# Expert stage: re-ordered gating, expert picks and bias on the Vector engine, with the matching tensor-engine order and semaphore counts

A Trainium2 kernel in raw Bass, reviewed for correctness before it was run.

## The reference

~~~python
import numpy as np
import jax
import jax.numpy as jnp
def _softmax(x, axis=-1):
    return jax.nn.softmax(x, axis=axis)
def _gelu(x):
    return jax.nn.gelu(x, approximate=True)
def _silu(x):
    return jax.nn.silu(x)
def _sigmoid(x):
    return jax.nn.sigmoid(x)
def _layernorm(x, axis=-1, eps=1e-05):
    m = jnp.mean(x, axis=axis, keepdims=True)
    v = jnp.var(x, axis=axis, keepdims=True)
    return (x - m) / jnp.sqrt(v + eps)
def _scatter_add(tgt, idx, src, axis=0):
    return tgt.at[idx].add(src)
def _segment_sum(src, seg, n):
    return jax.ops.segment_sum(src, seg, n)
kernel_name = 'mk_early_fusion_d2_tok_img1024_r4_7502e7'
def setup_inputs(seed: int=0):
    np.random.seed(seed)
    _w = jnp.asarray
    def _rec_inputs():
        import jax
        import jax.numpy as jnp
        _rk = jax.random.key(seed)
        x = -0.000348323 + 0.999952 * jax.random.normal(jax.random.fold_in(_rk, 1), (32, 3, 224, 224), jnp.float32)
        txt = -0.000563189 + 0.999639 * jax.random.normal(jax.random.fold_in(_rk, 2), (32, 77, 256), jnp.float32)
        return (x, txt)
    x, txt = _rec_inputs()
    def _L0_tok_setup():
        import jax, jax.numpy as jnp
        import numpy as np
        from jax import lax
        PATCH = 16
        key = jax.random.key(seed)
        k1, k2 = jax.random.split(key)
        B, C, IMG, HID = (32, 3, 96, 256)
        inputs = jax.random.normal(k1, (B, C, IMG, IMG), dtype=jnp.float32)
        flat = C * PATCH * PATCH
        W = jax.random.normal(k2, (flat, HID), dtype=jnp.float32) / np.sqrt(flat)
        return {'inputs': inputs, 'W': W}
    _L0_tok_all = _L0_tok_setup()
    _L0_tok_in = {k: v for k, v in _L0_tok_all.items() if k in ('W',)}
    del _L0_tok_all
    def _L0_attn_setup():
        import jax, jax.numpy as jnp
        import numpy as np
        B, S, HID = (2, 512, 256)
        NH, NKV, D = (16, 4, 64)
        SCALE = 1.0 / np.sqrt(D).astype(np.float32)
        SOFTCAP = 30.0
        WINDOW = 256
        NEG = -1e+30
        key = jax.random.key(seed)
        kx, kq, kk, kv, ko = jax.random.split(key, 5)
        std = 0.02
        return {'x': jax.random.normal(kx, (B, S, HID), jnp.float32), 'Wq': jax.random.normal(kq, (NH * D, HID), jnp.float32) * std, 'Wk': jax.random.normal(kk, (NKV * D, HID), jnp.float32) * std, 'Wv': jax.random.normal(kv, (NKV * D, HID), jnp.float32) * std, 'Wo': jax.random.normal(ko, (HID, NH * D), jnp.float32) * std}
    _L0_attn_all = _L0_attn_setup()
    _L0_attn_in = {k: v for k, v in _L0_attn_all.items() if k in ('Wq', 'Wk', 'Wv', 'Wo')}
    del _L0_attn_all
    def _L0_ffn_setup():
        import jax, jax.numpy as jnp
        import numpy as np
        D_MODEL, D_FF, RANK = (256, 1024, 64)
        B, S = (4, 1024)
        key = jax.random.key(seed)
        ks = jax.random.split(key, 7)
        return {'x': jax.random.normal(ks[0], (B, S, D_MODEL), dtype=jnp.float32), 'U1': jax.random.normal(ks[1], (D_MODEL, RANK), dtype=jnp.float32) * 0.02, 'V1': jax.random.normal(ks[2], (RANK, D_FF), dtype=jnp.float32) * 0.02, 'b1': jnp.zeros((D_FF,), dtype=jnp.float32), 'U2': jax.random.normal(ks[3], (D_FF, RANK), dtype=jnp.float32) * 0.02, 'V2': jax.random.normal(ks[4], (RANK, D_MODEL), dtype=jnp.float32) * 0.02, 'b2': jnp.zeros((D_MODEL,), dtype=jnp.float32)}
    _L0_ffn_all = _L0_ffn_setup()
    _L0_ffn_in = {k: v for k, v in _L0_ffn_all.items() if k in ('U1', 'V1', 'b1', 'U2', 'V2', 'b2')}
    del _L0_ffn_all
    def _L1_attn_setup():
        import math
        import jax, jax.numpy as jnp
        import numpy as np
        D_MODEL = 256
        N_HEADS = 16
        HEAD_DIM = D_MODEL // N_HEADS
        B, L = (2, 512)
        EPS = 1e-05
        def _gammas():
            return jnp.array([1.0 - 2.0 ** (-5 - math.floor(8 * i / N_HEADS)) for i in range(N_HEADS)], dtype=jnp.float32)
        def _decay_mask(seq_len):
            idx = jnp.arange(seq_len)
            diff = idx[:, None] - idx[None, :]
            g = _gammas()[:, None, None]
            pow_ = g ** jnp.maximum(diff, 0).astype(jnp.float32)
            return jnp.where(diff >= 0, pow_, 0.0)
        key = jax.random.key(seed)
        ks = jax.random.split(key, 7)
        s = 1.0 / math.sqrt(D_MODEL)
        x = jax.random.normal(ks[0], (B, L, D_MODEL), dtype=jnp.float32)
        Wq = jax.random.normal(ks[1], (N_HEADS, D_MODEL, HEAD_DIM), dtype=jnp.float32) * s
        Wk = jax.random.normal(ks[2], (N_HEADS, D_MODEL, HEAD_DIM), dtype=jnp.float32) * s
        Wv = jax.random.normal(ks[3], (N_HEADS, D_MODEL, HEAD_DIM), dtype=jnp.float32) * s
        gn_weight = jnp.ones((D_MODEL,), dtype=jnp.float32)
        gn_bias = jnp.zeros((D_MODEL,), dtype=jnp.float32)
        Wout = jax.random.normal(ks[4], (D_MODEL, D_MODEL), dtype=jnp.float32) * s
        return {'x': x, 'Wq': Wq, 'Wk': Wk, 'Wv': Wv, 'gn_weight': gn_weight, 'gn_bias': gn_bias, 'Wout': Wout}
    _L1_attn_all = _L1_attn_setup()
    _L1_attn_in = {k: v for k, v in _L1_attn_all.items() if k in ('Wq', 'Wk', 'Wv', 'gn_weight', 'gn_bias', 'Wout')}
    del _L1_attn_all
    def _L1_ffn_setup():
        import jax, jax.numpy as jnp
        import numpy as np
        B, S, D, E, H, O = (4, 512, 256, 8, 512, 256)
        key = jax.random.key(seed)
        ks = jax.random.split(key, 8)
        sd = 1.0 / np.sqrt(D)
        sh = 1.0 / np.sqrt(H)
        return {'x': jax.random.normal(ks[0], (B, S, D), dtype=jnp.float32), 'gate_w': jax.random.uniform(ks[1], (D, E), jnp.float32, -sd, sd), 'gate_b': jax.random.uniform(ks[2], (E,), jnp.float32, -sd, sd), 'expert_w': jax.random.uniform(ks[3], (E, D, H), jnp.float32, -sd, sd), 'expert_b': jax.random.uniform(ks[4], (E, H), jnp.float32, -sd, sd), 'out_w': jax.random.uniform(ks[5], (H, O), jnp.float32, -sh, sh), 'out_b': jax.random.uniform(ks[6], (O,), jnp.float32, -sh, sh)}
    _L1_ffn_all = _L1_ffn_setup()
    _L1_ffn_in = {k: v for k, v in _L1_ffn_all.items() if k in ('gate_w', 'gate_b', 'expert_w', 'expert_b', 'out_w', 'out_b')}
    del _L1_ffn_all
    return {'x': x, 'txt': txt, 'L0_tok_W': _L0_tok_in['W'], 'L0_attn_Wq': _L0_attn_in['Wq'], 'L0_attn_Wk': _L0_attn_in['Wk'], 'L0_attn_Wv': _L0_attn_in['Wv'], 'L0_attn_Wo': _L0_attn_in['Wo'], 'L0_ffn_U1': _L0_ffn_in['U1'], 'L0_ffn_V1': _L0_ffn_in['V1'], 'L0_ffn_b1': _L0_ffn_in['b1'], 'L0_ffn_U2': _L0_ffn_in['U2'], 'L0_ffn_V2': _L0_ffn_in['V2'], 'L0_ffn_b2': _L0_ffn_in['b2'], 'L1_attn_Wq': _L1_attn_in['Wq'], 'L1_attn_Wk': _L1_attn_in['Wk'], 'L1_attn_Wv': _L1_attn_in['Wv'], 'L1_attn_gn_weight': _L1_attn_in['gn_weight'], 'L1_attn_gn_bias': _L1_attn_in['gn_bias'], 'L1_attn_Wout': _L1_attn_in['Wout'], 'L1_ffn_gate_w': _L1_ffn_in['gate_w'], 'L1_ffn_gate_b': _L1_ffn_in['gate_b'], 'L1_ffn_expert_w': _L1_ffn_in['expert_w'], 'L1_ffn_expert_b': _L1_ffn_in['expert_b'], 'L1_ffn_out_w': _L1_ffn_in['out_w'], 'L1_ffn_out_b': _L1_ffn_in['out_b']}
def reference(x, txt, L0_tok_W, L0_attn_Wq, L0_attn_Wk, L0_attn_Wv, L0_attn_Wo, L0_ffn_U1, L0_ffn_V1, L0_ffn_b1, L0_ffn_U2, L0_ffn_V2, L0_ffn_b2, L1_attn_Wq, L1_attn_Wk, L1_attn_Wv, L1_attn_gn_weight, L1_attn_gn_bias, L1_attn_Wout, L1_ffn_gate_w, L1_ffn_gate_b, L1_ffn_expert_w, L1_ffn_expert_b, L1_ffn_out_w, L1_ffn_out_b):
    import jax
    import jax.numpy as jnp
    def _L0_tok_ref(inputs, W):
        import jax, jax.numpy as jnp
        import numpy as np
        from jax import lax
        PATCH = 16
        B, C, H, Wimg = inputs.shape
        patches = lax.conv_general_dilated_patches(inputs, filter_shape=[PATCH, PATCH], window_strides=[PATCH, PATCH], padding='VALID', dimension_numbers=('NCHW', 'HWIO', 'NCHW'))
        patches = patches.reshape(B, -1, C * PATCH * PATCH)
        return jnp.einsum('bnf,fh->bnh', patches, W)
    def _L0_attn_ref(x, Wq, Wk, Wv, Wo):
        import jax, jax.numpy as jnp
        import numpy as np
        B, S, HID = (2, 512, 256)
        NH, NKV, D = (16, 4, 64)
        SCALE = 1.0 / np.sqrt(D).astype(np.float32)
        SOFTCAP = 30.0
        WINDOW = 256
        NEG = -1e+30
        b, s, _ = x.shape
        n_rep = NH // NKV
        q = (x @ Wq.T).reshape(b, s, NH, D)
        k = (x @ Wk.T).reshape(b, s, NKV, D)
        v = (x @ Wv.T).reshape(b, s, NKV, D)
        k = jnp.repeat(k, n_rep, axis=2)
        v = jnp.repeat(v, n_rep, axis=2)
        scores = jnp.einsum('bqhd,bkhd->bhqk', q, k) * SCALE
        scores = SOFTCAP * jnp.tanh(scores / SOFTCAP)
        i = jnp.arange(s)[:, None]
        j = jnp.arange(s)[None, :]
        mask = (j <= i) & (j > i - WINDOW)
        scores = jnp.where(mask, scores, NEG)
        p = jax.nn.softmax(scores, axis=-1)
        o = jnp.einsum('bhqk,bkhd->bqhd', p, v).reshape(b, s, NH * D)
        return o @ Wo.T
    def _L0_ffn_ref(x, U1, V1, b1, U2, V2, b2):
        import jax, jax.numpy as jnp
        import numpy as np
        D_MODEL, D_FF, RANK = (256, 1024, 64)
        B, S = (4, 1024)
        P = jnp.einsum('bsd,dr->bsr', x, U1)
        H = jax.nn.gelu(jnp.einsum('bsr,rf->bsf', P, V1) + b1)
        Q = jnp.einsum('bsf,fr->bsr', H, U2)
        return jnp.einsum('bsr,rd->bsd', Q, V2) + b2
    def _L1_attn_ref(x, Wq, Wk, Wv, gn_weight, gn_bias, Wout):
        import math
        import jax, jax.numpy as jnp
        import numpy as np
        D_MODEL = 256
        N_HEADS = 16
        HEAD_DIM = D_MODEL // N_HEADS
        B, L = (2, 512)
        EPS = 1e-05
        def _gammas():
            return jnp.array([1.0 - 2.0 ** (-5 - math.floor(8 * i / N_HEADS)) for i in range(N_HEADS)], dtype=jnp.float32)
        def _decay_mask(seq_len):
            idx = jnp.arange(seq_len)
            diff = idx[:, None] - idx[None, :]
            g = _gammas()[:, None, None]
            pow_ = g ** jnp.maximum(diff, 0).astype(jnp.float32)
            return jnp.where(diff >= 0, pow_, 0.0)
        Bq, Lq, _ = x.shape
        Q = jnp.einsum('bld,hde->bhle', x, Wq)
        K = jnp.einsum('bld,hde->bhle', x, Wk)
        V = jnp.einsum('bld,hde->bhle', x, Wv)
        Dm = _decay_mask(Lq)
        scores = jnp.einsum('bhle,bhme->bhlm', Q, K) * Dm[None] / math.sqrt(HEAD_DIM)
        out = jnp.einsum('bhlm,bhme->bhle', scores, V)
        combined = out.transpose(0, 2, 1, 3).reshape(Bq, Lq, D_MODEL)
        c = combined.transpose(0, 2, 1).reshape(Bq, N_HEADS, HEAD_DIM, Lq)
        mean = jnp.mean(c, axis=(2, 3), keepdims=True)
        var = jnp.var(c, axis=(2, 3), keepdims=True)
        c = (c - mean) / jnp.sqrt(var + EPS)
        c = c.reshape(Bq, D_MODEL, Lq)
        c = c * gn_weight[None, :, None] + gn_bias[None, :, None]
        combined = c.transpose(0, 2, 1)
        return combined @ Wout
    def _L1_ffn_ref(x, gate_w, gate_b, expert_w, expert_b, out_w, out_b):
        import jax, jax.numpy as jnp
        import numpy as np
        B, S, D, E, H, O = (4, 512, 256, 8, 512, 256)
        Bq, Sq, Dq = x.shape
        xt = x.reshape(-1, Dq)
        logits = xt @ gate_w + gate_b
        idx = jnp.argmax(logits, axis=-1)
        all_out = jnp.einsum('td,edh->teh', xt, expert_w) + expert_b[None]
        onehot = jax.nn.one_hot(idx, expert_w.shape[0], dtype=x.dtype)
        sel = jnp.einsum('te,teh->th', onehot, all_out)
        out = sel @ out_w + out_b
        return out.reshape(Bq, Sq, -1)
    h = _L0_tok_ref(x, L0_tok_W)
    h = jnp.concatenate([h, txt], axis=1)
    h = h + _L0_attn_ref(_layernorm(h, axis=-1), L0_attn_Wq, L0_attn_Wk, L0_attn_Wv, L0_attn_Wo)
    h = h + _L0_ffn_ref(_layernorm(h, axis=-1), L0_ffn_U1, L0_ffn_V1, L0_ffn_b1, L0_ffn_U2, L0_ffn_V2, L0_ffn_b2)
    h = h + _L1_attn_ref(_layernorm(h, axis=-1), L1_attn_Wq, L1_attn_Wk, L1_attn_Wv, L1_attn_gn_weight, L1_attn_gn_bias, L1_attn_Wout)
    h = h + _L1_ffn_ref(_layernorm(h, axis=-1), L1_ffn_gate_w, L1_ffn_gate_b, L1_ffn_expert_w, L1_ffn_expert_b, L1_ffn_out_w, L1_ffn_out_b)
    return h
_drawn_inputs = setup_inputs
def setup_inputs(seed=0):
    import zlib
    import numpy as np
    out = dict(_drawn_inputs(seed))
    spreads = {'L0_ffn_b1': (0.0, 0.295),
     'L0_ffn_b2': (0.0, 0.1),
     'L1_attn_gn_weight': (1.0, 0.2),
     'L1_attn_gn_bias': (0.0, 0.1)}
    factors = {'L0_attn_Wq': 3.107,
     'L0_attn_Wk': 3.008,
     'L0_ffn_U1': 3.608,
     'L0_ffn_V1': 4.07,
     'L1_ffn_expert_b': 3.981,
     'L1_ffn_out_b': 3.209}
    for name, (base, spread) in spreads.items():
        noise = np.random.default_rng([zlib.crc32(name.encode()), seed]).standard_normal(out[name].shape)
        drawn = base * np.exp(spread * noise) if base else spread * noise
        out[name] = jnp.asarray(drawn.astype(out[name].dtype))
    for name, factor in factors.items():
        out[name] = (out[name] * factor).astype(out[name].dtype)
    return out
~~~

## The kernel before

This version passed the check below.

Parts that the change does not touch are left out, as marked.

~~~python
import concourse.bass as bass
import numpy as np
from concourse import mybir
from contextlib import ExitStack
F32 = mybir.dt.float32
F32R = mybir.dt.float32r
U32 = mybir.dt.uint32
ALU = mybir.AluOpType
ACT = mybir.ActivationFunctionType
B, IMG_TOK, TXT_TOK, D = 32, 196, 77, 256
S = IMG_TOK + TXT_TOK
SP = S + 1
P = 128
CH = [(0, 128), (128, 128), (256, S - 256)]
PATCH_F = 768
FK = PATCH_F // P
NH, NKV, HD = 16, 4, 64
CAP = 30.0
D_FF, RANK = 1024, 64
MF = D_FF // P
RP = 8
NE, EH = 8, 512
EPS = 1e-5
TOK_BLOCKS = B * IMG_TOK // P
EB = 7
W0 = 402
TW = S + 1 - 256
def build(nc, xT, txt, consts, w, out):
    ctx = ExitStack()
    with ctx:
        def sb(name, shape, dt=F32):
            return ctx.enter_context(nc.sbuf_tensor(name, shape, dt))
        def sem(name):
            return ctx.enter_context(nc.semaphore(name))
        h_img = nc.dram_tensor("h_img", (B * IMG_TOK, D), F32, kind="Internal").ap()
        moe_dram = nc.dram_tensor("moe_dram", (2, P, 2, NE, D), F32, kind="Internal").ap()
        h_ret = nc.dram_tensor("h_ret", (B * S, D), F32, kind="Internal").ap()
# ... lines 38 to 49 left out
        rwv = halves("rwv", [P, 2, D])
        gate = halves("gate_w", [P, 2, NE])
        b1 = sb("b1", [P, MF])
        u2 = sb("u2", [P, MF, RANK])
# ... lines 54 to 73 left out
        banks = ctx.enter_context(nc.psum_tensor("banks", [P, 8, 512], F32))
        psum = [banks[:, n, :] for n in range(8)]
        S_BANK, O_BANK, D_BANK, Y = psum[0:2], psum[2], psum[3], psum[4:8]
        QKV_BANK = [psum[0], psum[1], Y[0], Y[3]]
# ... lines 78 to 80 left out
        with stage1:
            def sb1(name, shape, dt=F32):
                return stage1.enter_context(nc.sbuf_tensor(name, shape, dt))
# ... lines 84 to 88 left out
            FIRST = ("wtok", "wq", "wk", "wv", "u1", "rwv", "gate_w")
            SECOND = {"wo": "wq", "v1": "wtok", "rwq": "wk", "rwk": "wv"}
# ... lines 91 to 260 left out
        with stage2:
            def sb2(name, shape, dt=F32):
                return stage2.enter_context(nc.sbuf_tensor(name, shape, dt))
            def sem2(name):
                return stage2.enter_context(nc.semaphore(name))
# ... lines 266 to 336 left out
            XT_BANK = {1: 6, 2: 4, 3: 5}
            RV_BANK = (Y[3], Y[0], Y[1])
            def qkv_bank(u):
                return QKV_BANK[u % 4]
            OP_BANK = (Y[1][:, 0:D], Y[2][:, 0:D], psum[2][:, 0:D])
            ZEROED = 10
            RQ_BANK, RK_BANK, RKT_BANK = (Y[3], Y[0]), (Y[1], Y[2]), (Y[2], Y[3])
            RS_AT = {8: (0, 1), 9: (2, 3), 10: (4, 5), 11: (6, 7, 8)}
# ... lines 345 to 800 left out
                        if hh == 1:
                            pe.wait_ge(p_saved, a + 1)
                        for m in range(4 * hh - 4, 4 * hh):
                            if m >= 4:
                                pe.wait_ge(gelu_done, MF * a + m - 3)
                            project(Y[(3 + m) % 4][:, 0:SP], [(w[:, m * P:(m + 1) * P], pt[:, :]) for w in v1]).then_inc(ff_ps, 1)
                    if hh == 4:
                        pe.wait_ge(qf_saved, a + 1)
                        for c, (t, r) in enumerate(CH):
                            mm(Y[c][0:r, 0:D], qf[:, t:t + r], v2[:, :], start=True, stop=True).then_inc(ffo_ps, 1)
                    if hh == 7:
                        for c, (t, r) in enumerate(CH):
                            if c < 2:
                                pe.wait_ge(rq_saved, 4 * a + 2 * c + 2)
                            else:
                                pe.wait_ge(rk_saved, 2 * a + 1)
                            tokens(RV_BANK[c][0:r, 0:D], xt[3], t, r, rwv).then_inc(rv_ps, 1)
                        for c in range(2):
                            if c == 0:
                                pe.wait_ge(rk_saved, 2 * a + 2)
                            else:
                                pe.wait_ge(rv_saved, 3 * a + 1)
                            t, r = CH[c]
                            tokens(RKT_BANK[c][0:r, 0:D], xt[3], t, r, rwk).then_inc(rkt_ps, 1)
                    if hh == 8:
                        pe.wait_ge(rkt_saved, 2 * a + 2)
                        pe.wait_ge(rv_saved, 3 * a + 3)
                        for c in range(2):
                            for m in range(2):
                                n = 2 * c + m
                                last = mm(Y[0][:, n * P:(n + 1) * P], rkt[:, c, m * P:(m + 1) * P], heads_of(c, m), start=True, stop=True)
                        last.then_inc(state_ps, 1)
                    for u in RS_AT.get(hh, ()):
                        if 3 <= u < 7:
                            pe.wait_ge(rs_masked, 9 * a + u - 2)
                        if u == 7:
                            pe.wait_ge(rs_masked, 9 * a + 6)
                        c = u // 4
                        t, r = CH[c]
                        pairs = [pr + 4 * m for pr in range(4) for m in range(2)] if u == 8 else (u % 4, u % 4 + 4)
                        for n, pr in enumerate(pairs):
                            m, q = pr // 4, 32 * (pr % 4)
                            if n in (2, 4, 6):
                                pe.drain()
                            last = mm(RS_BANK(u)[0:r, 2 * r * n:2 * r * (n + 1)].rearrange("p (e q) -> p e q", e=2),
                                      rk[q:q + 32, m, t:t + r], rq[q:q + 32, m, :, t:t + r], start=True, stop=True)
                        last.then_inc(rs_ps, 1)
                    if hh in (10, 11, 12):
                        retained(hh - 10, a)
                    if hh == 13:
                        pe.wait_ge(ct_saved, 3 * a + 3)
                        pe.wait_ge(gn_dve, 12 * a + 6)
                        mm(Y[0][:, 0:4], headavg[:, :], gmv[:, :, :].rearrange("p m s -> p (m s)"), start=True, stop=True)\
                            .then_inc(gn_ps, 1)
                def heads_of(c, m):
                    full = rv[:, c, 4 * m:4 * m + 4, :, :].rearrange("p r e d -> p r (e d)")
                    return bass.AP(full.tensor, full.offset, [list(full.ap[0]), [64, 4], [48, 2], [1, 16]])
                def retained(c, a):
                    t, r = CH[c]
                    if c == 0:
                        pe.wait_ge(state_saved, a + 1)
                    else:
                        pe.wait_ge(ct_saved, 3 * a + c)
                    pe.wait_ge(rs_masked, 9 * a + (4, 8, 9)[c])
                    for m in range(2):
                        o = m * D
                        for cc in range(c):
                            for e in range(2):
                                mm(Y[0][:, o:o + r], state[:, 2 * cc + m, :], rq[:, m, e, t:t + r],
                                   start=(cc == 0 and e == 0), stop=False, skip_group_check=True)
                        for q in range(4):
                            pr = 4 * m + q
                            for e in range(2):
                                last = mm(Y[0][32 * q:32 * q + 32, o:o + r], rv[0:r, c, pr, e, :], rs_sb[c % 2][0:r, q, m, e, 0:r],
                                          start=(c == 0 and e == 0), stop=(e == 1), skip_group_check=True)
                    last.then_inc(rpv_ps, 1)
                pe.wait_ge(zeroed, ZEROED)
                ln_transpose(1, 0)
                turns(pe, turn)
        stage3 = ExitStack()
        with stage3:
            def sb3(name, shape, dt=F32):
                return stage3.enter_context(nc.sbuf_tensor(name, shape, dt))
            def sem3(name):
                return stage3.enter_context(nc.semaphore(name))
            moe_hi = sb3("moe_hi", [P, 2, NE, D], F32R)
            moe_lo = sb3("moe_lo", [P, 2, NE, D], F32R)
            moe_in = sem3("moe_in")
            bias_split = sem3("bias_split")
            eh = sb3("eh", [P, 2, D])
            est = sb3("est", [P, 2, 6])
            emv = sb3("emv", [P, 2, 2])
            eve = sb3("eve", [P, 2])
            ers = sb3("ers", [P, 2])
            exn = sb3("exn", [P, 2, D])
            ext_hi = sb3("ext_hi", [P, 2, 2, P], F32R)
            ext_lo = sb3("ext_lo", [P, 2, 2, P], F32R)
            logit = sb3("logit", [P, 2, NE])
            top = sb3("top", [P, 2, NE])
            topi = sb3("topi", [P, 2, NE], U32)
            topf = sb3("topf", [P, 2])
            hot = sb3("hot", [P, 2, NE])
            hotT = sb3("hotT", [NE, 2, P], F32R)
            bias_hi = sb3("bias_hi", [NE, D], F32R)
            bias_lo = sb3("bias_lo", [NE, D], F32R)
            acc = sb3("acc", [P, 2, D])
            e_in, e_out = ([sem3(f"{n}{k}") for k in range(2)] for n in ("e_in", "e_out"))
            e_mv, e_rs, e_xn = sem3("e_mv"), sem3("e_rs"), sem3("e_xn")
            ext_ps, hi_saved, lo_saved = sem3("ext_ps"), sem3("hi_saved"), sem3("lo_saved")
            logit_ps, gated, hot_done = sem3("logit_ps"), sem3("gated"), sem3("hot_done")
            hot_ps, hot_saved, bias_ps = sem3("hot_ps"), sem3("hot_saved"), sem3("bias_ps")
            expert_ps, acc_step = sem3("expert_ps"), sem3("acc_step")
            block = stage3.enter_context(nc.Block())
            XB, LB, HB, BB, EBK = psum[0], psum[1], psum[2], psum[3], psum[4:8]
            NB = B * S // (2 * P)
            LAST = B * S - 2 * P * NB
            @block.sync
            def _(sp):
                def fetch(n, k, r, reuse):
                    if reuse:
                        sp.wait_ge(acc_step, 9 * (n - 2) + 1)
                    sp.dma_start(eh[0:r, k, :], h_ret[bass.ds(n * P, r), :]).then_inc(e_in[k], 16)
                fetch(0, 0, P, False)
                fetch(1, 1, P, False)
                sp.dma_start(moe_hi[:].bitcast(F32), moe_dram[0]).then_inc(moe_in, 16)
                sp.dma_start(moe_lo[:].bitcast(F32), moe_dram[1]).then_inc(moe_in, 16)
                with sp.Fori(1, NB) as i:
                    for k in range(2):
                        fetch(2 * i + k, k, P, True)
                fetch(2 * NB, 0, LAST, True)
            @block.gpsimd
            def _(pool):
                def rstd(n, k, r):
                    pool.wait_ge(e_mv, n + 1)
                    nc.gpsimd.tensor_tensor(eve[0:r, k:k + 1], emv[0:r, k, 1:2], eps[0:r, 0:1], ALU.add).then_inc(e_rs, 1)
                    pool.wait_ge(e_rs, 2 * n + 1)
                    nc.gpsimd.tensor_tensor(ers[0:r, k:k + 1], eve[0:r, k:k + 1], half[0:r, 0:1], ALU.pow).then_inc(e_rs, 1)
                with pool.Fori(0, NB) as i:
                    for k in range(2):
                        rstd(2 * i + k, k, P)
                rstd(2 * NB, 0, LAST)
            @block.scalar
            def _(act):
                def front(n, k, r):
                    act.wait_ge(ext_ps, n + 1)
                    nc.scalar.activation(ext_hi[:, k, :, 0:r], XB[:, 0:2 * P].rearrange("p (k t) -> p k t", k=2)[:, :, 0:r], ACT.Copy)\
                        .then_inc(hi_saved, 1)
                def mask_out(n, k, r):
                    act.wait_ge(hot_ps, n + 1)
                    nc.scalar.activation(hotT[:, k, 0:r], HB[0:NE, 0:r], ACT.Copy).then_inc(hot_saved, 1)
                def store(n, k, r):
                    act.wait_ge(acc_step, 9 * n + 9)
                    act.dma_start(out[bass.ds(n * P, r), :], acc[0:r, k, :]).then_inc(e_out[k], 16)
                front(0, 0, P)
                with act.Fori(0, NB - 1) as i:
                    for k in range(2):
                        mask_out(2 * i + k, k, P)
                        front(2 * i + k + 1, 1 - k, P)
                        store(2 * i + k, k, P)
                mask_out(2 * NB - 2, 0, P)
                front(2 * NB - 1, 1, P)
                store(2 * NB - 2, 0, P)
                mask_out(2 * NB - 1, 1, P)
                front(2 * NB, 0, LAST)
                store(2 * NB - 1, 1, P)
                mask_out(2 * NB, 0, LAST)
                store(2 * NB, 0, LAST)
                act.wait_ge(e_out[0], (NB + 1) * 16)
                act.wait_ge(e_out[1], NB * 16)
            @block.vector
            def _(dve):
                def stats(p, k, r):
                    dve.wait_ge(e_in[k], 16 * p + 16)
                    nc.vector.bn_stats(est[0:r, k, :], eh[0:r, k, :])
                    dve.drain()
                    nc.vector.bn_aggr(emv[0:r, k, :], est[0:r, k, :]).then_inc(e_mv, 1)
                def normalise(n, k, r):
                    dve.wait_ge(e_rs, 2 * n + 2)
                    nc.vector.tensor_scalar(exn[0:r, k, :], eh[0:r, k, :], emv[0:r, k, 0:1], ers[0:r, k:k + 1],
                                            ALU.subtract, ALU.mult).then_inc(e_xn, 1)
                def split(n, k, r):
                    dve.wait_ge(hi_saved, n + 1)
                    nc.vector.tensor_tensor(ext_lo[:, k, :, 0:r], XB[:, 0:2 * P].rearrange("p (k t) -> p k t", k=2)[:, :, 0:r],
                                            ext_hi[:, k, :, 0:r].bitcast(F32), ALU.subtract).then_inc(lo_saved, 1)
                def gate(n, k, r):
                    dve.wait_ge(logit_ps, n + 1)
                    nc.vector.tensor_tensor(logit[0:r, k, :], LB[0:r, 0:NE], gate_b[0:r, :], ALU.add)
                    dve.drain()
                    nc.vector.max(top[0:r, k, :], logit[0:r, k, :])
                    dve.drain()
                    nc.vector.max_index(topi[0:r, k, :], top[0:r, k, :], logit[0:r, k, :])
                    dve.drain()
                    nc.vector.tensor_copy(topf[0:r, k:k + 1], topi[0:r, k, 0:1])
                    dve.drain()
                    nc.vector.tensor_scalar(hot[0:r, k, :], iota8[0:r, :], topf[0:r, k:k + 1], None, ALU.is_equal).then_inc(hot_done, 1)
                def pick(p, n, k, r, e):
                    if e == 0:
                        if not isinstance(p, int) or p > 0:
                            dve.wait_ge(e_out[k], 16 * p)
                    else:
                        dve.wait_ge(acc_step, 9 * n + e + (e >= 4))
                    dve.wait_ge(expert_ps, 4 * n + e // 2 + 1)
                    nc.vector.scalar_tensor_tensor(out=acc[0:r, k, :], in0=EBK[e // 2][0:r, (e % 2) * D:(e % 2 + 1) * D],
                                                   scalar=hot[0:r, k, e:e + 1], in1=(acc if e else eh)[0:r, k, :],
                                                   op0=ALU.mult, op1=ALU.add).then_inc(acc_step, 1)
                def add_bias(n, k, r):
                    dve.wait_ge(acc_step, 9 * n + 4)
                    dve.wait_ge(bias_ps, n + 1)
                    nc.vector.tensor_tensor(acc[0:r, k, :], BB[0:r, 0:D], acc[0:r, k, :], ALU.add).then_inc(acc_step, 1)
                def step(p, n, k, r, nxt):
                    if nxt:
                        stats(nxt[0], 1 - k, nxt[1])
                    pick(p, n, k, r, 0)
                    pick(p, n, k, r, 1)
                    if nxt:
                        normalise(n + 1, 1 - k, nxt[1])
                    pick(p, n, k, r, 2)
                    pick(p, n, k, r, 3)
                    if nxt:
                        split(n + 1, 1 - k, nxt[1])
                    add_bias(n, k, r)
                    pick(p, n, k, r, 4)
                    pick(p, n, k, r, 5)
                    if nxt:
                        gate(n + 1, 1 - k, nxt[1])
                    pick(p, n, k, r, 6)
                    pick(p, n, k, r, 7)
                nc.vector.tensor_copy(bias_hi[:, :], moe_b[:, :]).then_inc(bias_split, 1)
                dve.wait_ge(bias_split, 1)
                nc.vector.tensor_tensor(bias_lo[:, :], moe_b[:, :], bias_hi[:, :].bitcast(F32), ALU.subtract).then_inc(bias_split, 1)
                stats(0, 0, P)
                normalise(0, 0, P)
                split(0, 0, P)
                gate(0, 0, P)
                step(0, 0, 0, P, (0, P))
                with dve.Fori(1, NB) as p:
                    step(p - 1, 2 * p - 1, 1, P, (p, P))
                    step(p, 2 * p, 0, P, (p, P))
                step(NB - 1, 2 * NB - 1, 1, P, (NB, LAST))
                step(NB, 2 * NB, 0, LAST, None)
            @block.tensor
            def _(pe):
                mm = nc.tensor.matmul
                def turn_x(n, k, r):
                    pe.wait_ge(e_xn, n + 1)
                    for kk in range(2):
                        last = nc.tensor.transpose(XB[:, kk * P:kk * P + r], exn[0:r, k, kk * P:(kk + 1) * P], ident[0:r, 0:r])
                    last.then_inc(ext_ps, 1)
                def logits(n, k, r):
                    pe.wait_ge(hi_saved, n + 1)
                    pe.wait_ge(lo_saved, n + 1)
                    terms = [(x, g, kk) for x in (ext_hi, ext_lo) for g in gate for kk in range(2)]
                    for t, (x, g, kk) in enumerate(terms):
                        last = mm(LB[0:r, 0:NE], x[:, k, kk, 0:r], g[:, kk, :], start=(t == 0), stop=(t == 7))
                    last.then_inc(logit_ps, 1)
                def turn_hot(n, k, r):
                    pe.wait_ge(hot_done, n + 1)
                    nc.tensor.transpose(HB[0:NE, 0:r], hot[0:r, k, :], ident[0:r, 0:r]).then_inc(hot_ps, 1)
                def bias(n, k, r):
                    pe.wait_ge(hot_saved, n + 1)
                    if not isinstance(n, int) or n > 0:
                        pe.wait_ge(acc_step, 9 * (n - 1) + 5)
                    mm(BB[0:r, 0:D], hotT[:, k, 0:r], bias_hi[:, :], start=True, stop=False)
                    mm(BB[0:r, 0:D], hotT[:, k, 0:r], bias_lo[:, :], start=False, stop=True).then_inc(bias_ps, 1)
                def experts(n, k, r, q):
                    if not isinstance(n, int) or n > 0:
                        pe.wait_ge(acc_step, 9 * (n - 1) + (2, 4, 7, 9)[q])
                    terms = [(x, g, kk) for x, g in ((ext_hi, moe_hi), (ext_hi, moe_lo), (ext_lo, moe_hi)) for kk in range(2)]
                    for t, (x, g, kk) in enumerate(terms):
                        last = mm(EBK[q][0:r, :], x[:, k, kk, 0:r], g[:, kk, 2 * q:2 * q + 2, :], start=(t == 0), stop=(t == 5))
                    last.then_inc(expert_ps, 1)
                def step(n, k, r, nxt):
                    experts(n, k, r, 0)
                    turn_hot(n, k, r)
                    experts(n, k, r, 1)
                    bias(n, k, r)
                    if nxt:
                        turn_x(n + 1, 1 - k, nxt)
                    experts(n, k, r, 2)
                    if nxt:
                        logits(n + 1, 1 - k, nxt)
                    experts(n, k, r, 3)
                turn_x(0, 0, P)
                logits(0, 0, P)
                pe.wait_ge(moe_in, 32)
                pe.wait_ge(bias_split, 2)
                step(0, 0, P, P)
                with pe.Fori(1, NB) as i:
                    step(2 * i - 1, 1, P, P)
                    step(2 * i, 0, P, P)
                step(2 * NB - 1, 1, P, LAST)
                step(2 * NB, 0, LAST, None)
def kernel(**inputs):
    import numpy as np
    import concourse.bacc as bacc
    from concourse.bass_utils import run_bass_kernel_spmd
    f32 = np.float32
    def tiles(a):
        return a.reshape(-1, P, a.shape[1]).transpose(1, 0, 2)
    g = {n: np.asarray(a) for n, a in inputs.items()}
    x = g["x"].reshape(B, 3, 14, 16, 14, 16).transpose(0, 1, 3, 5, 2, 4).reshape(TOK_BLOCKS, P, FK, P)
    wkT = g["L0_attn_Wk"].T.reshape(D, NKV, 1, HD)
    heads = lambda a: a.transpose(1, 0, 2).reshape(D, D)
    ew = g["L1_ffn_expert_w"]
    weights = {
        "wtok": tiles(g["L0_tok_W"]),
        "wq": tiles(g["L0_attn_Wq"].T), "wk": tiles(np.concatenate([wkT, wkT], 2).reshape(D, 2 * NKV * HD)),
        "wv": tiles(g["L0_attn_Wv"].T), "wo": tiles(g["L0_attn_Wo"].T),
        "u1": tiles(np.concatenate([g["L0_ffn_U1"]] * 2, 1)), "v1": np.concatenate([g["L0_ffn_V1"]] * 2, 0),
        "b1": g["L0_ffn_b1"].reshape(MF, P).T, "u2": tiles(g["L0_ffn_U2"]),
        "v2": np.concatenate([g["L0_ffn_V2"]] * 2, 0), "b2": np.broadcast_to(g["L0_ffn_b2"], (P, D)),
        "rwq": tiles(heads(g["L1_attn_Wq"])), "rwk": tiles(heads(g["L1_attn_Wk"])), "rwv": tiles(heads(g["L1_attn_Wv"])),
        "gnw": g["L1_attn_gn_weight"].reshape(2, P).T, "gnb": g["L1_attn_gn_bias"].reshape(2, P).T,
        "wout": tiles(g["L1_attn_Wout"]), "gate_w": tiles(g["L1_ffn_gate_w"]),
        "gate_b": np.broadcast_to(g["L1_ffn_gate_b"], (P, NE)),
        "ewT": ew.transpose(0, 2, 1).reshape(NE, 4, P, D).transpose(0, 2, 1, 3),
        "ebT": tiles(g["L1_ffn_expert_b"].T), "ow": tiles(g["L1_ffn_out_w"]),
        "ob": np.broadcast_to(g["L1_ffn_out_b"], (NE, D)),
    }
    p, q = np.arange(P)[:, None], np.arange(P)[None, :]
    tri = (q >= p).astype(f32)
    window = (p > np.arange(TW)[None, :]).astype(f32)
    tail = (np.arange(TW)[None, :] >= np.arange(CH[2][1])[:, None]).astype(f32)
    gamma = np.array([1.0 - 2.0 ** (-5 - i // 2) for i in range(NH)])
    chan = np.arange(D)
    power = gamma[chan // 16][:, None] ** np.arange(SP)[None, :]
    parity = (chan // 16 % 2)[:, None, None] == np.arange(2)[None, :, None]
    dec_q = power[:, None, :] * parity / 4.0
    dec_kt = (1.0 / power)[:, 0:2 * P].T.reshape(2, P, D).transpose(1, 0, 2)
    tables = {
        "iota8": np.broadcast_to(np.arange(NE, dtype=f32), (P, NE)), "ident": np.eye(P, dtype=f32),
        "lower": -(p >= 64).astype(f32), "half": np.full((P, 3), -0.5, f32), "eps": np.full((P, 3), EPS, f32),
        "pmask": np.concatenate([tri, np.ones((P, P), f32), window, tri], 1), "tmask": tail, "tri": tri,
        "blockdiag": (p // 16 == q // 16).astype(f32), "headavg": (p // 16 == q // 16).astype(f32) / 16,
        "dec_q": dec_q.reshape(2, P, 2, SP).transpose(1, 0, 2, 3), "dec_k": tiles(1.0 / power), "dec_kt": dec_kt,
    }
    nc = bacc.Bacc("TRN2", target_bir_lowering=False, num_devices=1)
    arrays = {}
    def give(name, a):
        a = np.ascontiguousarray(a)
        arrays[name] = a
        return nc.dram_tensor(name, a.shape, mybir.dt.from_np(a.dtype), kind="ExternalInput").ap()
    xT = give("patches", x.transpose(0, 3, 2, 1))
    txt = give("txt_rows", g["txt"].reshape(B * TXT_TOK, D))
    flat = ("wtok", "wq", "wk", "wv", "wo", "u1", "v1", "rwq", "rwk", "rwv", "gate_w")
    w = {n: give(f"w_{n}", a.reshape(P, -1) if n in flat else a) for n, a in weights.items()}
    consts = {n: give(f"c_{n}", a.astype(f32)) for n, a in tables.items()}
    out = nc.dram_tensor("out_rows", (B * S, D), F32, kind="ExternalOutput").ap()
    build(nc, xT, txt, consts, w, out)
    r = run_bass_kernel_spmd(nc, [arrays], core_ids=[0])
    return np.asarray(r.results[0]["out_rows"]).reshape(B, S, D)
~~~

## The change

The change re-times the two-slot pipeline of the expert stage. Gating for a token block moves from the previous block's step to the start of its own step. On the tensor engine, expert matmul group 1 now issues ahead of the mask transpose, group 2 ahead of the bias, and group 3 ahead of the next block's logits. The bias is now added after the sixth pick instead of the fourth, and the `acc_step` thresholds on both engines are renumbered to match.

~~~diff
--- before.py
+++ after.py
@@ -997,42 +997,40 @@
                     if e == 0:
                         if not isinstance(p, int) or p > 0:
                             dve.wait_ge(e_out[k], 16 * p)
                     else:
-                        dve.wait_ge(acc_step, 9 * n + e + (e >= 4))
+                        dve.wait_ge(acc_step, 9 * n + e + (e >= 6))
                     dve.wait_ge(expert_ps, 4 * n + e // 2 + 1)
                     nc.vector.scalar_tensor_tensor(out=acc[0:r, k, :], in0=EBK[e // 2][0:r, (e % 2) * D:(e % 2 + 1) * D],
                                                    scalar=hot[0:r, k, e:e + 1], in1=(acc if e else eh)[0:r, k, :],
                                                    op0=ALU.mult, op1=ALU.add).then_inc(acc_step, 1)
                 def add_bias(n, k, r):
-                    dve.wait_ge(acc_step, 9 * n + 4)
+                    dve.wait_ge(acc_step, 9 * n + 6)
                     dve.wait_ge(bias_ps, n + 1)
                     nc.vector.tensor_tensor(acc[0:r, k, :], BB[0:r, 0:D], acc[0:r, k, :], ALU.add).then_inc(acc_step, 1)
                 def step(p, n, k, r, nxt):
                     if nxt:
                         stats(nxt[0], 1 - k, nxt[1])
+                    gate(n, k, r)
                     pick(p, n, k, r, 0)
                     pick(p, n, k, r, 1)
                     if nxt:
                         normalise(n + 1, 1 - k, nxt[1])
                     pick(p, n, k, r, 2)
                     pick(p, n, k, r, 3)
+                    pick(p, n, k, r, 4)
+                    pick(p, n, k, r, 5)
                     if nxt:
                         split(n + 1, 1 - k, nxt[1])
                     add_bias(n, k, r)
-                    pick(p, n, k, r, 4)
-                    pick(p, n, k, r, 5)
-                    if nxt:
-                        gate(n + 1, 1 - k, nxt[1])
                     pick(p, n, k, r, 6)
                     pick(p, n, k, r, 7)
                 nc.vector.tensor_copy(bias_hi[:, :], moe_b[:, :]).then_inc(bias_split, 1)
                 dve.wait_ge(bias_split, 1)
                 nc.vector.tensor_tensor(bias_lo[:, :], moe_b[:, :], bias_hi[:, :].bitcast(F32), ALU.subtract).then_inc(bias_split, 1)
                 stats(0, 0, P)
                 normalise(0, 0, P)
                 split(0, 0, P)
-                gate(0, 0, P)
                 step(0, 0, 0, P, (0, P))
                 with dve.Fori(1, NB) as p:
                     step(p - 1, 2 * p - 1, 1, P, (p, P))
                     step(p, 2 * p, 0, P, (p, P))
@@ -1058,29 +1056,29 @@
                     nc.tensor.transpose(HB[0:NE, 0:r], hot[0:r, k, :], ident[0:r, 0:r]).then_inc(hot_ps, 1)
                 def bias(n, k, r):
                     pe.wait_ge(hot_saved, n + 1)
                     if not isinstance(n, int) or n > 0:
-                        pe.wait_ge(acc_step, 9 * (n - 1) + 5)
+                        pe.wait_ge(acc_step, 9 * (n - 1) + 7)
                     mm(BB[0:r, 0:D], hotT[:, k, 0:r], bias_hi[:, :], start=True, stop=False)
                     mm(BB[0:r, 0:D], hotT[:, k, 0:r], bias_lo[:, :], start=False, stop=True).then_inc(bias_ps, 1)
                 def experts(n, k, r, q):
                     if not isinstance(n, int) or n > 0:
-                        pe.wait_ge(acc_step, 9 * (n - 1) + (2, 4, 7, 9)[q])
+                        pe.wait_ge(acc_step, 9 * (n - 1) + (2, 4, 6, 9)[q])
                     terms = [(x, g, kk) for x, g in ((ext_hi, moe_hi), (ext_hi, moe_lo), (ext_lo, moe_hi)) for kk in range(2)]
                     for t, (x, g, kk) in enumerate(terms):
                         last = mm(EBK[q][0:r, :], x[:, k, kk, 0:r], g[:, kk, 2 * q:2 * q + 2, :], start=(t == 0), stop=(t == 5))
                     last.then_inc(expert_ps, 1)
                 def step(n, k, r, nxt):
                     experts(n, k, r, 0)
+                    experts(n, k, r, 1)
                     turn_hot(n, k, r)
-                    experts(n, k, r, 1)
+                    experts(n, k, r, 2)
                     bias(n, k, r)
                     if nxt:
                         turn_x(n + 1, 1 - k, nxt)
-                    experts(n, k, r, 2)
+                    experts(n, k, r, 3)
                     if nxt:
                         logits(n + 1, 1 - k, nxt)
-                    experts(n, k, r, 3)
                 turn_x(0, 0, P)
                 logits(0, 0, P)
                 pe.wait_ge(moe_in, 32)
                 pe.wait_ge(bias_split, 2)
~~~

## The check

The check is the build for the chip, then a run in the instruction-level simulator with its race detector on. The run must end, and the outputs must be finite and agree with the reference within bounds. The ways it can end:

A. it passes
B. a data race: two accesses to the same memory (SBUF, PSUM or DRAM) that nothing orders, a PSUM bank conflict among them
C. a semaphore race: a wait that different increments can meet, or an increment or clear that is not ordered with a wait and can change what the wait sees
D. deadlock or hang: instructions wait on each other for ever, whether the build finds the cycle, the simulator stops, or the run times out
E. NaN or inf turns up in an output or on the way
F. wrong values: finite, but they differ from the reference by more than the check allows
G. a read of memory that was never written or still holds another tile's data, or an access out of bounds
H. the build refuses the kernel: no space, an operand or instruction that the hardware rules do not allow, or a check of the builder such as low-precision accumulation
I. the chip stops the program with an error

## The review, before the run

**Order after the change.** B*S = 8736, so NB = 34 and LAST = 32.
- Vector, step n: stats(n+1), gate(n), picks 0–1, normalise(n+1), picks 2–5, split(n+1), add_bias(n), picks 6–7.
- Tensor, step n: experts 0, experts 1, turn_hot(n), experts 2, bias(n), turn_x(n+1), experts 3, logits(n+1).

**acc_step counts.** Picks 0–5 bring it to 9n+1 … 9n+6, add_bias to 9n+7, picks 6 and 7 to 9n+8 and 9n+9.
- `9 * n + e + (e >= 6)` gives 9n+5 for pick 5, 9n+7 for pick 6 and 9n+8 for pick 7. All are right.
- add_bias waits for 9n+6, which is right.
- Bank release `(2, 4, 6, 9)[q]` matches the picks that last read each EBK bank. `9 * (n - 1) + 7` matches the BB read.
- The fetch threshold 9(n-2)+1 and the store threshold 9n+9 still hold.

**Deadlock.** gate(n) needs logits(n), the last tensor work of step n-1. That needs split(n), which follows pick 5 of n-1. split(n) needs front(n), then turn_x(n), which follows bias(n-1), mask_out(n-1) and turn_hot(n-1). turn_hot(n-1) needs gate(n-1), at the head of vector step n-1. experts(n,3) needs only 9(n-1)+9. No cycle appears, and the final step without `nxt` is consistent.

**PSUM banks.**
- XB: logits waits on `hi_saved` and `lo_saved` before the next turn_x. split waits on `hi_saved`, so the ACT and Vector reads do not overlap.
- LB: turn_hot(n) waits on `hot_done`, after the gate's read and before logits(n+1).
- HB: bias(n) waits on `hot_saved` before the next turn_hot.
- BB and EBK: the thresholds above.

**SBUF slots.** For ext_lo, pick 7 of n-1 waited for all four expert groups before split(n+1) overwrites the slot. For ext_hi and hotT, ACT's earlier store wait orders the reuse. The old reader of exn is ordered through `hi_saved`. For acc, `e_out[k]` is awaited up to 16p.

**Least trusted place: hot between gate and pick 0.** The last gate instruction writes `hot[0:r, k, :]` and increments `hot_done`. The next vector data instruction is now pick 0, which reads `scalar=hot[0:r, k, e:e + 1]`. Between them stand only the `e_out[k]` wait (absent at p = 0) and `dve.wait_ge(expert_ps, 4 * n + e // 2 + 1)`.

At n = 0 that wait is expert_ps ≥ 1, met by experts(0,0). The tensor engine issues that group before turn_hot(0), the only place that waits on `hot_done`. So expert_ps ≥ 1 says nothing about the gate. The same holds for every n: expert_ps ≥ 4n+1 depends on logits(n) and acc_step of n-1, never on gate(n). The vector stream neither waits on `hot_done` nor drains here.

The old order covered this. gate(n+1) was followed by picks 6 and 7 of n, where pick 7 waits on pick 6's increment. Then came stats, which contains `dve.drain()`. Now stats precedes gate(n), so its drain is on the wrong side. Pick 1 and later are ordered by waiting for pick 0's acc_step.

Program order does not excuse it. The Trainium skill's VectorE page reports a per-partition scalar operand produced by the immediately preceding Vector instruction being read stale when no semaphore lies between. The kernel itself drains between every dependent pair in gate, including `topf` into the `is_equal` scalar. A detector that makes those drains necessary should report this read-after-write at the first step.

**Other points.** Shapes, dtypes and allocations are unchanged. Moving the bias in the sum changes only fp32 rounding. Each semaphore keeps a single producer stream.

Chances: A 9%, B 85%, C 1%, D 2%, E 0.5%, F 1.5%, G 0.5%, H 0.3%, I 0.2%.
Forecast: B

## The result

The version failed with a data race.

~~~text
RaceCondition: Single-core race (core 0)
READ(hot) without proper synchronization with prior op WRITE(hot) which is DVE instruction #3322, but this READ is only synchronized with DVE instructions through #3321.
Prior Instruction I-6301 : DVE TensorScalarPtr out=[dt.float32@hot_set:[[16, 128], [1, 8]]] in=[dt.float32@iota8_set:[[8, 128], [1, 8]], dt.float32@topf_set:[[2, 128], [1, 1]]] op0=AluOpType.is_equal reverse0=False op1=AluOpType.bypass reverse1=False apply_transpose=False is_tensor_scalar_addr=False is_scalar_tensor_tensor=False is_tensor_tensor_scan=False negate_second_output=False  update:S[hot_done]++1
Current Instruction I-6303 : DVE TensorScalarPtr wait:S[expert_ps]>=1 out=[dt.float32@acc_set:[[512, 128], [1, 256]]] in=[dt.float32@banks_set+2048:[[4096, 128], [1, 256]], dt.float32@hot_set:[[16, 128], [1, 1]], dt.float32@eh_set:[[512, 128], [1, 256]]] op0=AluOpType.mult reverse0=False op1=AluOpType.add reverse1=False apply_transpose=False is_tensor_scalar_addr=False is_scalar_tensor_tensor=True is_tensor_tensor_scan=False negate_second_output=False  update:S[acc_step]++1
~~~

## The repair

A later version passed the same check. Against the failing version:

~~~diff
--- before.py
+++ after.py
@@ -991,32 +991,33 @@
                     nc.vector.max_index(topi[0:r, k, :], top[0:r, k, :], logit[0:r, k, :])
                     dve.drain()
                     nc.vector.tensor_copy(topf[0:r, k:k + 1], topi[0:r, k, 0:1])
                     dve.drain()
                     nc.vector.tensor_scalar(hot[0:r, k, :], iota8[0:r, :], topf[0:r, k:k + 1], None, ALU.is_equal).then_inc(hot_done, 1)
                 def pick(p, n, k, r, e):
                     if e == 0:
                         if not isinstance(p, int) or p > 0:
                             dve.wait_ge(e_out[k], 16 * p)
+                        dve.wait_ge(hot_done, n + 1)
                     else:
                         dve.wait_ge(acc_step, 9 * n + e + (e >= 6))
                     dve.wait_ge(expert_ps, 4 * n + e // 2 + 1)
                     nc.vector.scalar_tensor_tensor(out=acc[0:r, k, :], in0=EBK[e // 2][0:r, (e % 2) * D:(e % 2 + 1) * D],
                                                    scalar=hot[0:r, k, e:e + 1], in1=(acc if e else eh)[0:r, k, :],
                                                    op0=ALU.mult, op1=ALU.add).then_inc(acc_step, 1)
                 def add_bias(n, k, r):
                     dve.wait_ge(acc_step, 9 * n + 6)
                     dve.wait_ge(bias_ps, n + 1)
                     nc.vector.tensor_tensor(acc[0:r, k, :], BB[0:r, 0:D], acc[0:r, k, :], ALU.add).then_inc(acc_step, 1)
                 def step(p, n, k, r, nxt):
+                    gate(n, k, r)
                     if nxt:
                         stats(nxt[0], 1 - k, nxt[1])
-                    gate(n, k, r)
                     pick(p, n, k, r, 0)
                     pick(p, n, k, r, 1)
                     if nxt:
                         normalise(n + 1, 1 - k, nxt[1])
                     pick(p, n, k, r, 2)
                     pick(p, n, k, r, 3)
                     pick(p, n, k, r, 4)
                     pick(p, n, k, r, 5)
                     if nxt:
~~~

## Which parts matter

Each of these was run through the same check:

- only the part of the repair at lines 1000 to 1000 (from `else:`) of the failing version: passed the check
- only the part of the repair at lines 1011 to 1013 (from `if nxt:`) of the failing version: failed with a data race, as before

## Why

The fault is a same-engine read-after-write on `hot`. The last instruction of `gate`, `nc.vector.tensor_scalar(hot[0:r, k, :], ...)`, writes the one-hot mask and raises `hot_done`. The change puts `gate(n, k, r)` directly in front of `pick(p, n, k, r, 0)`, which reads `scalar=hot[0:r, k, e:e + 1]`. Nothing between them waits for the write.

For `e == 0` the pick has two possible waits. The `e_out[k]` wait is skipped when p is the integer 0. The other is `dve.wait_ge(expert_ps, 4 * n + e // 2 + 1)`. On the tensor engine, `experts(n, k, r, 0)` comes before `turn_hot(n, k, r)`, where `hot_done` is awaited, so that expert count can be reached without the mask having been written.

The message is this pair at n = 0. The reader waits only for `S[expert_ps]>=1`, which is 4·0 + 0 + 1. It reads `banks_set+2048`, which is bank 4 × 512 = `EBK[0]`, and it takes `eh_set` as the addend, so it is pick 0 of block 0. The writer is the `is_equal` with `update:S[hot_done]++1`. The reader is ordered only through #3321, one instruction short of the write. That agrees with the last `dve.drain()` in `gate`, which stands before the mask write.

The earlier version ran the same pick with the same waits and passed:
- For block 0, `gate(0, 0, P)` came before `stats` of the first step, and the `dve.drain()` in `stats` stood between write and read.
- For later blocks, picks 6 and 7 of the previous block followed `gate`, and pick 7 waited on pick 6's increment.

The change removed both covers.

The added `dve.wait_ge(hot_done, n + 1)` in `pick` removes the fault. `gate` raises `hot_done` once per block, so n + 1 means that `gate(n)` has finished. Later picks are chained behind pick 0 through `acc_step`. This part alone passed, so it is sufficient, and it is a cure: it waits for the completion of the very write that is read.

Moving `gate` ahead of `stats` is not needed, and alone it still failed with a data race. It does bring the drain of `stats` back between the two, but only in steps that have a `nxt`. `step(NB, 2 * NB, 0, LAST, None)` runs no `stats`, so there `gate` is again followed at once by pick 0.

That last step is the likely place of the remaining race, but the message of that run is not shown. Any gain in time from the move is not shown either.

## On a chip

It could do harm: pick 0 may scale expert 0's output by an old or unwritten mask column and give wrong values with no error. The Trainium skill's page on VectorE perf modes measured stale reads of a per-partition scalar written by the instruction just before it with no semaphore between, there with a `tensor_reduce` as the writer. This pair was not run on a chip, and a long wait on `expert_ps` or `e_out` might hide it in some steps.

## The review in hindsight

The review forecast the right letter and named the exact pair. The deciding step was to ask what `expert_ps >= 4n+1` proves: it looked at the tensor engine's order, found `experts(n, k, r, 0)` ahead of `turn_hot`, and concluded that the count "says nothing about the gate". It also saw that the drain in `stats` had ended up on the wrong side of `gate`.

One thing was left unsaid. The review lists the drain in `stats` as part of the old cover without noting that `stats` is skipped when `nxt` is None. For the final step of the old order the only wait that covered `hot` was that of pick 7 on pick 6, in the step before. A reader could infer from the review that putting `gate` back before `stats` would be enough; the run of that part alone failed.

## What to carry to other kernels

When a producer is moved next to its consumer on the same engine, list the waits and drains that used to lie between them and check which remain; program order alone does not cover a scalar operand. A wait on another engine's counter orders the read only if that engine, directly or through others, waited for the producer before it counted. Prefer a wait on the producer's own semaphore to a drain that belongs to a neighbouring helper, and check the first and last steps, where an optional helper may be missing.
